# A change to a kernel

A Trainium2 kernel in Tile. Each change is traced through the code before it is run; then its result is given, and at the end why.

## The inputs

The reference program's inputs, by name, type and shape:

~~~text
x: float32 [3125, 256]
src: int32 [53125]
dst: int32 [53125]
edge_type_200: int32 [53125]
edge_weight: float32 [53125]
L0_gnn_Ws: float32 [4, 256, 64]
L0_gnn_bs: float32 [4, 64]
L0_gnn_aw: float32 [4, 129]
L0_gnn_ab: float32 [4]
L0_ffn_gate_w: float32 [256, 16]
L0_ffn_gate_b: float32 [16]
L0_ffn_w1: float32 [16, 256, 512]
L0_ffn_w2: float32 [16, 256, 512]
L0_ffn_w3: float32 [16, 512, 256]
L1_gnn_rel_emb: float32 [200, 256]
L1_gnn_weight_neighbor: float32 [256, 256]
L1_gnn_a: float32 [768, 1]
L1_gnn_W3: float32 [768, 768]
L1_gnn_loop_weight: float32 [256, 256]
L1_gnn_evolve_loop_weight: float32 [256, 256]
L1_ffn_attention_mask: float32 [8, 1, 1, 256]
L1_ffn_wr: float32 [256, 1]
L1_ffn_br: float32 [1]
L1_ffn_w1: float32 [256, 1024]
L1_ffn_b1: float32 [1024]
L1_ffn_w2: float32 [1024, 256]
L1_ffn_b2: float32 [256]
~~~

## The kernel

This version passes the check below. Parts that the changes do not touch are left out, as marked.

~~~python
from contextlib import ExitStack
import concourse.bass as bass
import concourse.tile as tile
from concourse import mybir
from concourse.bass import ds
from concourse._compat import with_exitstack
from concourse.masks import make_identity
F32 = mybir.dt.float32
BF16 = mybir.dt.bfloat16
F16 = mybir.dt.float16
I32 = mybir.dt.int32
AF = mybir.ActivationFunctionType
OP = mybir.AluOpType
AX = mybir.AxisListType
ENG = mybir.EngineType
P = 128
EPS = 1e-5
class _Kernel:
    def __init__(self, ctx, tc, a, out):
        self.ctx, self.tc, self.nc, self.a, self.out = ctx, tc, tc.nc, a, out
        self.N, self.D = a["x"].shape
        self.E = a["src"].shape[0]
        self.NT = -(-self.N // P)
        self.NP = self.NT * P
# ... lines 25 to 27 left out
        self.SC, self.SJ, self.CH = 32, 8, 8
# ... lines 29 to 43 left out
        self.half = self.N // 2
        self.main = ctx.enter_context(tc.tile_pool(name="main", bufs=1))
# ... lines 46 to 49 left out
        self.dram = ctx.enter_context(
            tc.tile_pool(name="dram", bufs=1, space=bass.MemoryType.DRAM)
        )
    def ps_a(self, name):
        return self.psum.tile([P, 1024], F32, tag="A", name=name, bufs=2)
    def ps_b(self, name):
        return self.psum.tile([P, 512], F32, tag="B", name=name, bufs=4)
    def row_bcast(self, dst, src, n, offset=0):
        ap = bass.AP(tensor=src.tensor, offset=src.offset + offset, ap=[[0, P], [1, n]])
        self.nc.sync.dma_start(dst, ap)
# ... lines 60 to 64 left out
        for ins in loads:
# ... lines 66 to 69 left out
        self.ident = c.tile([P, P], F32, name="ident")
        make_identity(nc, self.ident)
        self.ones = c.tile([P, P], F32, name="ones")
        nc.vector.memset(self.ones, 1.0)
        self.before = c.tile([P, P], F32, name="before")
# ... lines 75 to 82 left out
        nc.gpsimd.iota(iota_i, pattern=[[1, 512]], base=0, channel_multiplier=0)
        self.iota = c.tile([P, 512], F32, name="iota")
        nc.vector.tensor_copy(self.iota, iota_i)
        part_i = self.work.tile([P, 1], I32, name="part_i", bufs=1)
        nc.gpsimd.iota(part_i, pattern=[[1, 1]], base=0, channel_multiplier=1)
# ... lines 88 to 91 left out
        self.norow = c.tile([P, 1], F32, name="norow")
# ... lines 93 to 97 left out
        nc, NT = self.nc, self.NT
        self.x = self.main.tile([P, NT, self.D], F32, name="x")
        full = self.N // P
# ... lines 101 to 107 left out
    def layer_norm(self, name):
        xn = self.normed(name)
        self.norm_tiles(xn, 0, self.NT)
        return xn
    def normed(self, name):
        return self.main.tile([P, self.NT, self.D], F32, tag="xn", name=name)
    def norm_tiles(self, xn, t0, t1):
        nc = self.nc
        mv = self.work.tile([P, self.NT, 2], F32, name="ln_mv", bufs=2)
        for t in range(t0, t1):
            st = self.work.tile([P, 6], F32, name="ln_st", bufs=4)
            nc.vector.bn_stats(st, self.x[:, t, :])
            nc.vector.bn_aggr(mv[:, t, :], st)
        rs = self.work.tile([P, self.NT], F32, name="ln_rs", bufs=2)
        nc.scalar.activation(rs[:, t0:t1], mv[:, t0:t1, 1], AF.Sqrt, bias=self.eps)
        nc.vector.reciprocal(rs[:, t0:t1], rs[:, t0:t1])
        for t in range(t0, t1):
            nc.vector.tensor_scalar(
                xn[:, t, :], self.x[:, t, :], mv[:, t, 0:1], rs[:, t : t + 1],
                op0=OP.subtract, op1=OP.mult,
            )
# ... lines 129 to 138 left out
        cum = pool.tile([P, nb, cols], F32, name=f"{name}_cum")
# ... lines 140 to 145 left out
        ps = self.ps_b(f"{name}_ps")
        nc.tensor.matmul(ps[:, :nb], self.before, cnt, start=True, stop=True)
        ps2 = self.ps_b(f"{name}_ps2")
# ... lines 149 to 158 left out
        base = pool.tile([P, nb], F32, name=f"{name}_base")
# ... lines 160 to 175 left out
        rows, rest = divmod(self.E, EC)
# ... lines 177 to 188 left out
    def sort_constants(self, c):
        nc, EC, NT = self.nc, self.EC, self.NT
        NS, C, NK = self.NS, self.SC, self.NK
        def row(name, pattern, n, dt, base=0, mult=0):
# ... lines 193 to 197 left out
        J, KC = self.SJ, NK // self.CH
        with self.tc.tile_pool(name="rows", bufs=1) as rows:
# ... lines 200 to 204 left out
        self.room = c.tile([P, NT], F32, name="room")
        nc.vector.memset(self.room, float(self.tiles[0] * P // self.CH))
        nc.vector.memset(self.room[:, NT - 1 :], float(self.tiles[-1] * P // self.CH))
        self.num_p = num_p.rearrange("p (r j) -> p r j", j=J)
# ... lines 209 to 227 left out
        with self.tc.tile_pool(name=f"{name}_init", bufs=1) as pool:
# ... lines 229 to 238 left out
        with self.tc.tile_pool(name=f"{name}_init", bufs=1) as pool:
# ... lines 240 to 245 left out
    def sort_edges(self, pool, rp, name, seg, other, value, bits, tab, help, roomy):
        nc, tc, EC, NT, MT, OT = self.nc, self.tc, self.EC, self.NT, self.MT, self.OT
        NS, C, NK, CH, J = self.NS, self.SC, self.NK, self.CH, self.SJ
        KC, PT = NK // CH, P // CH
        assert CH == 8 and PT == 16
        V = tab.shape[1] // CH
        st = {}
        def tl(shape, dt, nm, at=rp, **kw):
            return at.tile(shape, dt, name=f"{name}_{nm}", **kw)
        def tmp(dt, nm="tmp"):
            return rp.tile([P, EC], dt, tag="row", name=f"{name}_{nm}", bufs=16 if roomy else 7)
        def load_in():
# ... lines 258 to 275 left out
            if bits:
                for i, (sh, m) in enumerate(((0, 2047), (11, 2047), (22, 1023))):
                    v = tmp(I32)
                    nc.vector.tensor_scalar(
                        v, vi, sh, m, op0=OP.logical_shift_right, op1=OP.bitwise_and
# ... lines 281 to 286 left out
        def places():
# ... lines 288 to 334 left out
            base = small("base")
# ... lines 336 to 341 left out
            pos = tl([P, EC], F32, "pos")
            nc.vector.tensor_scalar(pos, bf, float(NT), 8191.0, op0=OP.is_ge, op1=OP.mult)
            for b in range(NT):
# ... lines 345 to 348 left out
                cum = tmp(F32, "cum")
# ... lines 350 to 393 left out
            at = tl([P, NS, KC], F32, "at")
            for s in range(NS):
                ge = tl([P, KC, 2 * NT], F32, "ge", bufs=2)
# ... lines 397 to 414 left out
            to = tl([P, NS * KC], I32, "to", pool)
# ... lines 416 to 429 left out
            pi = tmp(I32)
# ... lines 431 to 443 left out
        sent = []
        def move(s, mp):
            pp, kp, dig, to = st["pp"], st["kp"], st["dig"], st["to"]
            ps = self.ps_b(f"{name}_mv")
            for j0 in range(0, C, J):
                t0 = s * C + j0
                hp = tl([P, P, J], F16, "hp", mp, bufs=3)
# ... lines 451 to 454 left out
                hk = tl([P, NK, J], F16, "hk", mp, bufs=2)
# ... lines 456 to 482 left out
        def load():
            nb, m = self.KB, MT // self.KB
            st["idx"] = self.main.tile([P, MT], I32, tag="idx", name=f"{name}_idx")
            st["row"] = self.main.tile([P, MT], F32, tag="row", name=f"{name}_row")
            st["val"] = self.main.tile([P, MT], F32, tag="val", name=f"{name}_val")
            wide = [self.dram.tile([MT, P], BF16, name=f"{name}_w{i}") for i in range(1 + (not bits))]
            with tc.tile_pool(name=f"{name}_back", bufs=1) as bp:
                tk = bp.tile([P, nb, P, V], F16, name=f"{name}_tk")
                rows = tab[: MT * PT, :].rearrange("(k a) (e v) -> k (a e) v", a=PT, v=V)
                for i in range(nb):
                    ld = nc.sync.dma_start(tk[:m, i], rows[i * m : (i + 1) * m])
                    for s in sent:
                        tc.add_manual_dep(
                            ld.ins, s.ins.name,
                            mybir.DependencyInfo(
                                mybir.DependencyClass.Sync, mybir.DependencyReason.DATA
                            ),
                            reason="sorted records",
                        )
                def turned(v):
                    pt = self.psum.tile([P, 1024], F16, tag="B", name=f"{name}_pt", bufs=4)
                    for i in range(nb):
                        nc.tensor.transpose(
                            pt[:, i * P : i * P + m], tk[:m, i, :, v], self.ident_h[:m, :m]
                        )
                    return pt[:, : nb * P].rearrange("p (i k) -> p i k", k=P)[:, :, :m]
                def kept(t):
                    return t.rearrange("p (i k) -> p i k", k=m)
                nc.vector.tensor_scalar(
                    kept(st["idx"]), turned(0), float(self.half), None, op0=OP.add
                )
                nc.vector.tensor_scalar(kept(st["row"]), turned(1), -1.0, None, op0=OP.add)
                for i, w in enumerate(wide):
                    wb = bp.tile([P, nb, P], BF16, name=f"{name}_wb{i}")
                    nc.vector.tensor_copy(wb[:m], tk[:m, :, :, 1 + i])
                    nc.sync.dma_start(w.rearrange("(i k) p -> k i p", k=m), wb[:m])
                if bits:
                    d = [bp.tile([P, MT], I32, name=f"{name}_d{v}") for v in range(3)]
                    for v in range(3):
                        nc.vector.tensor_copy(kept(d[v]), turned(2 + v))
                    self.join_bits(st["val"].bitcast(I32), d)
                else:
                    nc.vector.tensor_copy(kept(st["val"]), turned(2))
            st["wide"] = wide
            return st
# ... lines 528 to 549 left out
    def edges_beyond(self, name, st, table, width, near, W, message, sums):
        nc, tc, V, nv = self.nc, self.tc, st["V"], near.shape[2]
        PT = P // self.CH
# ... lines 553 to 559 left out
        with tc.If(more > 0):
            with tc.tile_pool(name=f"{name}_far", bufs=1) as pool:
                def tl(nm, shape, dt=F32):
                    return pool.tile([P] + shape, dt, name=f"{name}_{nm}")
                acc = tl("acc", [self.NB, W])
                nc.vector.memset(acc, 0.0)
                with tc.For_i(0, more) as k:
# ... lines 567 to 580 left out
                    rows = tl("rows", [width])
                    nc.gpsimd.indirect_dma_start(
                        out=rows, out_offset=None, in_=table,
                        in_offset=bass.IndirectOffsetOnAxis(ap=idx[:, 0:1], axis=0),
# ... lines 585 to 610 left out
    def edge_stages(self, pool, st, table, width, into, near, others, messages, W, sums, finish):
# ... lines 612 to 626 left out
        def gather(g, b, k, n, head, last):
            if head:
                now[b] = [spread(i, b) for i in range(len(st["wide"]))]
            rows = pool.tile([P, G, into], F32, name="rows", bufs=3)
            for j in range(n):
                nc.gpsimd.indirect_dma_start(
                    out=rows[:, j, :width], out_offset=None, in_=table,
                    in_offset=bass.IndirectOffsetOnAxis(
# ... lines 635 to 637 left out
            sh = [P, n, P]
# ... lines 639 to 643 left out
            lo = (k - self.first[b]) // 2
# ... lines 645 to 668 left out
        def add(g, b, k, n, head, last, oh, msg):
            if head:
                now["sum"] = sums2[:, b % 2 * 512 : (b % 2 + 1) * 512]
            ps = now["sum"]
# ... lines 673 to 684 left out
    def pipelined(self, stages, fill=()):
        groups, done = self.edge_groups(), {}
        fill = iter(fill)
# ... lines 688 to 696 left out
    def heads_features(self):
        nc, a, NT, D = self.nc, self.a, self.NT, self.D
        H, _, O = a["L0_gnn_Ws"].shape
        self.H, self.O = H, O
        HO, C = H * O, D // P
# ... lines 702 to 712 left out
        with self.tc.tile_pool(name="feat", bufs=2) as pool:
            w = pool.tile([P, C, HO + 2 * H], F32, name="w_feat", bufs=1)
            bias = pool.tile([P, HO + 2 * H], F32, name="b_feat", bufs=1)
# ... lines 716 to 746 left out
    def heads_edges(self, st, fill, done):
        nc, NT, H, O, G, MT = self.nc, self.NT, self.H, self.O, self.GRP, self.MT
        HO, W = H * O, self.W0
# ... lines 750 to 770 left out
        with self.tc.tile_pool(name="edge0", bufs=2) as pool:
# ... lines 772 to 804 left out
    def gate(self, pool):
        nc, a, NT, D = self.nc, self.a, self.NT, self.D
        NE = a["L0_ffn_w1"].shape[0]
        C = D // P
# ... lines 809 to 817 left out
        ends = list(range(5, NT - 4, 5)) + [NT - 2, NT]
        def done(b):
# ... lines 820 to 822 left out
            t0, t1 = ends[i - 1] if i else 0, b + 1
# ... lines 824 to 839 left out
    def experts(self, fill):
        nc, tc, a, NT, D = self.nc, self.tc, self.a, self.NT, self.D
        NE, _, HID = a["L0_ffn_w1"].shape
        C, HC = D // P, HID // P
        RT = (2 * self.NP + NE * (P - 1)) // P
        J = self.SJ
        with tc.tile_pool(name="moe", bufs=2) as pool:
            xtab, pr = self.xtab, self.logits
            ytab = self.dram.tile([P * RT, D], F32, name="ytab")
            sh = [P, NT, NE]
# ... lines 850 to 863 left out
            hot, top = [], []
            tmp = big("tmp")
            for i in range(2):
                v, ix, oh = col(f"top{i}"), col(f"ix{i}"), big(f"hot{i}")
                nc.vector.tensor_reduce(v, pr, AX.X, OP.max)
                nc.vector.tensor_tensor(tmp, pr, wide(v), op=OP.is_lt)
                nc.vector.scalar_tensor_tensor(
                    tmp, tmp, float(NE), ie, op0=OP.mult, op1=OP.add
                )
                nc.vector.tensor_reduce(ix, tmp, AX.X, OP.min)
                nc.vector.tensor_scalar(ix, ix, float(NE - 1), None, op0=OP.min)
                nc.vector.tensor_tensor(oh, ie, wide(ix), op=OP.is_equal)
                if i == 0:
                    nc.vector.scalar_tensor_tensor(
                        pr, oh, -2.0, pr, op0=OP.mult, op1=OP.add
                    )
                hot.append(oh)
                top.append(v)
            gs = col("gs")
            nc.vector.tensor_add(gs, top[0], top[1])
            nc.vector.reciprocal(gs, gs)
            for v in top:
                nc.vector.tensor_mul(v, v, gs)
            both = big("both")
            nc.vector.tensor_add(both, hot[0], hot[1])
            cum, bk = self.ranked(pool, lambda e: both[:, :, e], NE, NT, RT, "moe")
            cumv = cum.rearrange("p e t -> p t e")
            NC = 2 * NT
            ni = pool.tile([P, RT * J], I32, name="num_ri", bufs=1)
            nc.gpsimd.iota(ni, pattern=[[1, RT], [0, J]], base=0, channel_multiplier=0)
            num_r = pool.tile([P, RT, J], F16, name="num_r", bufs=1)
            nc.vector.tensor_copy(num_r.rearrange("p r j -> p (r j)"), ni)
            ti = pool.tile([P, 2, NT], I32, name="tok_i", bufs=1)
            nc.gpsimd.iota(ti, pattern=[[0, 2], [P, NT]], base=0, channel_multiplier=1)
            tok = pool.tile([P, NC], F16, name="tok", bufs=1)
            nc.vector.tensor_scalar(
                tok, ti.rearrange("p i t -> p (i t)"), -float(self.half), None, op0=OP.add
            )
            lo = pool.tile([P, NC], F16, name="lo", bufs=1)
            hi = pool.tile([P, NC], F16, name="hi", bufs=1)
            pi = pool.tile([P, NC], I32, name="place", bufs=1)
            for i in range(2):
                pos = col(f"pos{i}")
                nc.vector.tensor_mul(tmp, hot[i], cumv)
                nc.vector.tensor_reduce(pos, tmp, AX.X, OP.add)
                nc.vector.tensor_copy(pi[:, i * NT : (i + 1) * NT], pos)
            place = [pi[:, i * NT : (i + 1) * NT] for i in range(2)]
            bits = pool.tile([P, NC], I32, name="place_b", bufs=1)
            nc.vector.tensor_scalar(bits, pi, P - 1, None, op0=OP.bitwise_and)
            nc.vector.tensor_copy(lo, bits)
            bits = pool.tile([P, NC], I32, name="place_c", bufs=1)
            nc.vector.tensor_scalar(bits, pi, 7, None, op0=OP.logical_shift_right)
            nc.vector.tensor_copy(hi, bits)
            pw = self.ps_b("ps_who")
            for j0 in range(0, NC, J):
                n = min(J, NC - j0)
                hp = pool.tile([P, P, J], F16, name="who_p")
                nc.vector.tensor_tensor(
                    hp[:, :, :n], self.num_p[:, :, :n],
                    lo[:, None, j0 : j0 + n].to_broadcast([P, P, n]), op=OP.is_equal,
                )
                hk = pool.tile([P, RT, J], F16, name="who_k")
                nc.vector.tensor_tensor(
                    hk[:, :, :n], num_r[:, :, :n],
                    hi[:, None, j0 : j0 + n].to_broadcast([P, RT, n]), op=OP.is_equal,
                )
                nc.vector.tensor_tensor(
                    hk[:, :, :n], hk[:, :, :n],
                    tok[:, None, j0 : j0 + n].to_broadcast([P, RT, n]), op=OP.mult,
                )
                for j in range(n):
                    nc.tensor.matmul(
                        pw[:, :RT], hp[:, :, j], hk[:, :, j],
                        start=(j0 + j == 0), stop=(j0 + j == NC - 1),
                    )
            who = pool.tile([P, RT], I32, name="who", bufs=1)
            nc.vector.tensor_scalar(who, pw[:, :RT], float(self.half), None, op0=OP.add)
            expert = pool.tile([1, RT], I32, name="expert", bufs=1)
            nc.vector.tensor_copy(expert, bk)
            live = {}
            def come(k):
                e = self.load_values(expert[0:1, k : k + 1], ENG.SP, NE - 1)[0]
                w12 = pool.tile([P, 2, C, HID], F32, name="w12", bufs=3)
                for i, w in enumerate(("L0_ffn_w1", "L0_ffn_w2")):
# ... lines 948 to 951 left out
                w3 = pool.tile([P, HC, D], F32, name="w3", bufs=4)
# ... lines 953 to 956 left out
                nc.gpsimd.indirect_dma_start(
                    out=xg, out_offset=None, in_=xtab,
                    in_offset=bass.IndirectOffsetOnAxis(ap=who[:, k : k + 1], axis=0),
                )
                live[k] = w12, w3, self.transposed(xg, D, "x_t", evac=nc.vector.tensor_copy)
            def hidden(k):
                w12, w3, xt = live.pop(k)
                ph = self.ps_a("ps_h")
                for i in range(2):
                    for c in range(C):
                        nc.tensor.matmul(
                            ph[:, i * HID : (i + 1) * HID], xt[:, c, :], w12[:, i, c, :],
                            start=(c == 0), stop=(c == C - 1),
                        )
                hid = pool.tile([P, HID], F32, name="hid")
                nc.scalar.activation(hid, ph[:, :HID], AF.Silu)
                nc.vector.tensor_mul(hid, hid, ph[:, HID : 2 * HID])
                live[k] = w3, hid
            def turned(k):
                w3, hid = live.pop(k)
                live[k] = w3, self.transposed(hid, HID, "h_t")
            def result(k):
                w3, ht = live.pop(k)
                py = self.ps_b("ps_y")
                for c in range(HC):
                    nc.tensor.matmul(
                        py[:, :D], ht[:, c, :], w3[:, c, :], start=(c == 0), stop=(c == HC - 1)
                    )
                y = pool.tile([P, D], F32, name="y")
                nc.vector.tensor_copy(y, py[:, :D])
                nc.scalar.dma_start(ytab[k * P : (k + 1) * P, :], y)
            per = -(-len(fill) // RT)
            come(0)
            for k in range(RT + 1):
# ... lines 991 to 998 left out
                for step in fill[k * per : (k + 1) * per]:
                    step()
            for t in range(NT):
                for i in range(2):
                    yg = pool.tile([P, D], F32, name="yg", bufs=6)
                    nc.gpsimd.indirect_dma_start(
                        out=yg, out_offset=None, in_=ytab,
                        in_offset=bass.IndirectOffsetOnAxis(ap=place[i][:, t : t + 1], axis=0),
                    )
                    nc.vector.scalar_tensor_tensor(
                        self.x[:, t, :], yg, top[i][:, t : t + 1], self.x[:, t, :],
                        op0=OP.mult, op1=OP.add,
                    )
    def relations_features(self):
        nc, a, NT, D = self.nc, self.a, self.NT, self.D
        C = D // P
        R = a["L1_gnn_rel_emb"].shape[0]
        self.R, self.W1 = R, D + 1
        W3 = a["L1_gnn_W3"].shape[0]
        self.table1 = self.dram.tile([self.NP, D + 1], F32, name="table1")
# ... lines 1019 to 1025 left out
        with self.tc.tile_pool(name="rel", bufs=2) as pool:
# ... lines 1027 to 1029 left out
            self.row_bcast(av, a["L1_gnn_a"], W3)
            wv = pool.tile([P, W3 // P], F32, name="wv", bufs=1)
            for c in range(W3 // P):
                nc.vector.scalar_tensor_tensor(
                    w3[:, c, :], w3[:, c, :], 1.0, av, op0=OP.mult, op1=OP.mult,
                    accum_out=wv[:, c : c + 1],
# ... lines 1036 to 1043 left out
            for r0 in range(0, R, P):
# ... lines 1045 to 1047 left out
                pt = self.ps_b("ps_rt")
                for c in range(C):
                    nc.tensor.transpose(
                        pt[:, c * P : c * P + n], re[:n, c * P : (c + 1) * P], self.ident[:n, :n]
                    )
                    nc.vector.tensor_copy(rt[:, c, r0 : r0 + n], pt[:, c * P : c * P + n])
            for r0 in range(0, R, P):
                n = min(P, R - r0)
                pw = self.ps_b("ps_rw")
                for c in range(C):
                    nc.tensor.matmul(
                        pw[:n, :D], rt[:, c, r0 : r0 + n], wx[:, c, :D],
                        start=(c == 0), stop=(c == C - 1),
                    )
                nc.vector.tensor_copy(self.rel_w[:n, r0 // P, :D], pw[:n, :D])
                pc = self.ps_b("ps_rc")
# ... lines 1064 to 1074 left out
            ps = self.ps_b("ps_rs")
            for c in range(C):
                nc.tensor.matmul(
                    ps[:, :R], wv[:, 2 * C + c : 2 * C + c + 1].to_broadcast([P, P]), rt[:, c, :],
                    start=(c == 0), stop=(c == C - 1),
                )
            nc.vector.tensor_copy(self.rel_s, ps[:, :R])
            self.h1 = self.layer_norm("xn2")
            t1v = self.table1.rearrange("(t p) c -> p t c", p=P)
            for t0 in range(0, NT, 5):
                f = pool.tile([P, 5, D + 2], F32, name="f1")
                n = min(5, NT - t0)
                for t in range(t0, t0 + n):
                    xt = self.transposed(self.h1[:, t, :], D, "x_t")
                    pf = self.ps_b("ps_f1")
# ... lines 1090 to 1094 left out
                    nc.vector.tensor_copy(f[:, t - t0, :], pf[:, : D + 2])
                nc.vector.tensor_copy(self.near1[:, t0 : t0 + n, :], f[:, :n, D + 1 :])
                nc.sync.dma_start(t1v[:, t0 : t0 + n, :], f[:, :n, : D + 1])
    def relations_edges(self, st):
        nc, a, NT, D, R, G, MT = self.nc, self.a, self.NT, self.D, self.R, self.GRP, self.MT
        C = D // P
        W, R0 = D + 1 + R, D + 1
        def weight(al, s, t):
            nc.vector.scalar_tensor_tensor(s, s, 0.01, s, op0=OP.mult, op1=OP.max)
# ... lines 1104 to 1106 left out
        def far(pool, rows, near, val, oh):
            msg = pool.tile([P, W], F32, name="far_m1")
            s = pool.tile([P, 3], F32, name="far_s1")
            nc.vector.scalar_tensor_tensor(
                msg[:, R0:], self.iota[:, :R], val, self.rel_s,
                op0=OP.is_equal, op1=OP.mult, accum_out=s[:, 0:1],
            )
            nc.vector.tensor_add(s[:, 0:1], s[:, 0:1], near)
            nc.vector.tensor_add(s[:, 0:1], s[:, 0:1], rows[:, D:])
            weight(s[:, 1:2], s[:, 0:1], s[:, 2:3])
            nc.vector.tensor_scalar(msg[:, R0:], self.iota[:, :R], val, None, op0=OP.is_equal)
            nc.vector.tensor_copy(msg[:, :R0], rows)
            nc.vector.tensor_scalar(oh, oh, s[:, 1:2], None, op0=OP.mult)
            return msg
        self.edges_beyond("s1", st, self.table1, R0, self.near1, W, far, self.sums1)
        with self.tc.tile_pool(name="edge1", bufs=2) as pool:
# ... lines 1123 to 1126 left out
            for i, w in enumerate(("L1_gnn_loop_weight", "L1_gnn_evolve_loop_weight")):
                nc.sync.dma_start(lw[:, :, i, :], a[w].rearrange("(c p) d -> p c d", p=P))
            def messages(k, n, rows, near, oh):
                s = pool.tile([P, 3, G], F32, name="s1")
                nc.vector.tensor_add(s[:, 0, :n], near[:, :n, 0], rows[:, :n, D])
                weight(s[:, 1, :n], s[:, 0, :n], s[:, 2, :n])
                sh = [P, n, R]
                nc.vector.tensor_tensor(
                    rows[:, :n, R0:], self.numbers[:, None, :R].to_broadcast(sh),
                    st["val"][:, k : k + n, None].to_broadcast(sh), op=OP.is_equal,
# ... lines 1137 to 1142 left out
                return ow, rows
            def finish(t, acc):
                pt = self.ps_b("ps_cnt")
                rc = [(r0, min(P, R - r0)) for r0 in range(0, R, P)]
                ct = pool.tile([P, len(rc), P], F32, name="ct")
                for i, (r0, n) in enumerate(rc):
                    nc.tensor.transpose(
                        pt[:n, i * P : (i + 1) * P], acc[:, R0 + r0 : R0 + r0 + n], self.ident
                    )
                    nc.scalar.copy(ct[:n, i, :], pt[:n, i * P : (i + 1) * P])
                pr = self.ps_b("ps_rel")
                for i, (r0, n) in enumerate(rc):
                    nc.tensor.matmul(
                        pr[:, : D + 1], ct[:n, i, :], self.rel_w[:n, i, :],
                        start=(i == 0), stop=(i == len(rc) - 1),
                    )
                ht = self.transposed(self.h1[:, t, :], D, "x_t")
                pw = self.ps_b("ps_loop")
                for c in range(C):
                    nc.tensor.matmul(
                        pw[:, : 2 * D], ht[:, c, :], lw[:, c].rearrange("p i d -> p (i d)"),
                        start=(c == 0), stop=(c == C - 1),
                    )
                xt = self.x[:, t, :]
                v = pool.tile([P, D], F32, name="agg")
                nc.vector.tensor_add(v, acc[:, :D], pr[:, :D])
                nc.vector.scalar_tensor_tensor(xt, v, 0.0, xt, op0=OP.max, op1=OP.add)
                has = pool.tile([P, 2], F32, name="has")
                nc.vector.tensor_scalar(has[:, 0:1], pr[:, D : D + 1], 0.0, None, op0=OP.is_gt)
                nc.vector.tensor_scalar(has[:, 1:2], pr[:, D : D + 1], 0.0, None, op0=OP.is_le)
                for i in range(2):
                    nc.vector.scalar_tensor_tensor(
# ... lines 1175 to 1288 stand in the diff
        nc = self.nc
        self.ones_row = self.main.tile([P, self.EC], F32, name="ones_row")
        nc.vector.memset(self.ones_row, 1.0)
        tab0, tab1 = self.edge_table("s0", 5), self.edge_table("s1", 3)
        tc = self.tc
        with tc.tile_pool(name="sort_c", bufs=1) as consts:
            self.sort_constants(consts)
            with tc.tile_pool(name="sort0", bufs=1) as pool:
                with tc.tile_pool(name="rank0", bufs=1) as rank:
                    ranking, steps, load = self.sort_edges(
                        pool, rank, "s0", a["src"], a["dst"], a["edge_weight"], True, tab0,
                        nc.gpsimd, True,
                    )
                    for _ in ranking:
                        pass
                self.load_x()
                with tc.tile_pool(name="move0", bufs=1) as moves:
                    for step in steps:
                        step(moves)
                self.sums0 = self.zero_sums("sums0", self.D + a["L0_gnn_Ws"].shape[0])
                self.sums1 = self.zero_sums("sums1", self.D + 1 + a["L1_gnn_rel_emb"].shape[0])
            self.heads_features()
            st = load()
            with tc.tile_pool(name="sort1", bufs=1) as pool:
                with tc.tile_pool(name="rank1", bufs=1) as rank:
                    ranking, steps, load = self.sort_edges(
                        pool, rank, "s1", a["dst"], a["src"], a["edge_type_200"], False, tab1,
                        nc.vector, False,
                    )
                    self.heads_edges(st, ranking, self.gate(pool))
# ... lines 1319 to 1326 stand in the diff
_INS = [
    "x", "src", "dst", "edge_type_200", "edge_weight",
    "L0_gnn_Ws", "L0_gnn_bs", "L0_gnn_aw", "L0_gnn_ab",
    "L0_ffn_gate_w", "L0_ffn_gate_b", "L0_ffn_w1", "L0_ffn_w2", "L0_ffn_w3",
    "L1_gnn_rel_emb", "L1_gnn_weight_neighbor", "L1_gnn_a", "L1_gnn_W3",
    "L1_gnn_loop_weight", "L1_gnn_evolve_loop_weight",
    "L1_ffn_wr", "L1_ffn_br", "L1_ffn_w1", "L1_ffn_b1", "L1_ffn_w2", "L1_ffn_b2",
]
_OUTS = [((3125, 256), "float32")]
def kernel(**inputs):
    import numpy as _np
    import concourse.bacc as _bacc
    import concourse.tile as _tile
    from concourse import mybir as _mybir
    from concourse.bass_utils import run_bass_kernel_spmd as _run
    nc = _bacc.Bacc("TRN2", target_bir_lowering=False, num_devices=1)
    arrays, args = {}, {}
    for name in _INS:
        v = _np.ascontiguousarray(inputs[name])
        arrays[f"in_{name}_dram"] = v
        args[name] = nc.dram_tensor(
            f"in_{name}_dram", v.shape, _mybir.dt.from_np(v.dtype), kind="ExternalInput"
        ).ap()
    outs = []
    for i, (shape, dtype) in enumerate(_OUTS):
        dt = _mybir.dt.from_np(_np.dtype(dtype))
        outs.append(nc.dram_tensor(f"out_{i}_dram", shape, dt, kind="ExternalOutput").ap())
# ... lines 1354 to 1358 left out
~~~

## The check

Each version is built for the chip and then run in the instruction-level simulator with its race detector on. The run must end, and the outputs must be finite and agree with the reference within bounds. A version can fail by a data race, a semaphore race, a deadlock, NaN or inf, wrong values, a read of memory that it has not written, or a refusal by the build. The simulator fills memory that was never written with NaN and refuses most reads of bytes that still belong to an earlier tile. Tile gives a tile its slot at its first write; tiles of one tag take their slots in the order in which the code first writes them, while other ready work may be reordered; a deadlock over slots is found when the kernel is built. The race detector takes semaphore waits and drains, with what follows from them, as order. Queue order serves between TensorE's matmuls and transposes, except in the row-tile case below; on another engine it does not order a compute instruction's write after an earlier compute instruction's read, whatever the distance. It also counts as data races, when nothing orders them, two engines on one PSUM bank and 32-partition quadrant, reads included; two matmuls from different row tiles of one tiling mode into one bank and quadrant; and two Pool instructions in which different Q7 cores both read or both write the same 16 partitions, the cores being counted from each operand's start partition. A wait on an engine's compute instruction covers its earlier compute instructions. Most reads of SBUF or PSUM bytes last written under another tensor's name are refused, padding included.

## Change 1, to the kernel above

~~~diff
--- before.py
+++ after.py
@@ -1175,114 +1175,276 @@
                         xt, pw[:, i * D : (i + 1) * D], has[:, i : i + 1], xt,
                         op0=OP.mult, op1=OP.add,
                     )
+                self.route(t)
             others = [(self.pcols[:, 1 + i : 2 + i], self.rel_p[:, i]) for i in range(-(-R // P))]
             self.pipelined(self.edge_stages(
                 pool, st, self.table1, R0, W, near, others, messages, W, self.sums1, finish
             ))
+    def router(self, pool):
+        nc, tc, a, N, NT, D = self.nc, self.tc, self.a, self.N, self.NT, self.D
+        HID = a["L1_ffn_w1"].shape[1]
+        C, HC, J = D // P, HID // P, self.SJ
+        w1 = pool.tile([P, C, HID], F32, name="w1")
+        nc.sync.dma_start(w1, a["L1_ffn_w1"].rearrange("(c p) h -> p c h", p=P))
+        w2 = pool.tile([P, HC, D], F32, name="w2")
+        nc.sync.dma_start(w2, a["L1_ffn_w2"].rearrange("(c p) d -> p c d", p=P))
+        b2 = pool.tile([P, D], F32, name="b2")
+        self.row_bcast(b2, a["L1_ffn_b2"], D)
+        wr = pool.tile([P, D], F32, name="wr")
+        self.row_bcast(wr, a["L1_ffn_wr"], D)
+        br = pool.tile([P, 1], F32, name="br")
+        self.row_bcast(br, a["L1_ffn_br"], 1)
+        b1r = pool.tile([HC, P], F32, name="b1r")
+        nc.sync.dma_start(b1r, a["L1_ffn_b1"].rearrange("(c p) -> c p", p=P))
+        pb = self.ps_b("ps_b1")
+        nc.tensor.transpose(pb[:, :HC], b1r, self.ident[:HC, :HC])
+        b1 = pool.tile([P, HC], F32, name="b1")
+        nc.vector.tensor_copy(b1, pb[:, :HC])
+        self.ffn_w = w1, w2, b1, b2
+        self.wc = wc = pool.tile([P, NT], F32, name="wc")
+        self.ztab = self.dram.tile([self.NP, 2 * D + 1], F32, name="ztab")
+        zv = self.ztab.rearrange("(t p) c -> p t c", p=P)
+        self.kept = []
+        z = self.h1
+        ends = list(range(4, NT - 4, 4)) + [NT - 3, NT]
+        full = N // P
+        def route(b):
+            if b + 1 not in ends:
+                return
+            i = ends.index(b + 1)
+            t0, t1 = ends[i - 1] if i else 0, b + 1
+            self.norm_tiles(z, t0, t1)
+            for t in range(t0, t1):
+                junk = pool.tile([P, D], F32, name="junk", bufs=2)
+                nc.vector.scalar_tensor_tensor(
+                    junk, z[:, t, :], 1.0, wr, op0=OP.mult, op1=OP.mult,
+                    accum_out=wc[:, t : t + 1],
+                )
+            nc.vector.tensor_scalar(wc[:, t0:t1], wc[:, t0:t1], br, None, op0=OP.add)
+            nc.sync.dma_start(zv[:, t0:t1, :D], z[:, t0:t1, :])
+            nc.sync.dma_start(zv[:, t0:t1, 2 * D], wc[:, t0:t1])
+            nc.vector.tensor_add(
+                self.x[:, t0:t1, :], self.x[:, t0:t1, :], z[:, t0:t1, :]
+            )
+            nc.sync.dma_start(zv[:, t0:t1, D : 2 * D], self.x[:, t0:t1, :])
+            e = min(t1, full)
+            self.kept.append(nc.sync.dma_start(
+                self.out[t0 * P : e * P, :].rearrange("(t p) d -> p t d", p=P),
+                self.x[:, t0:e, :],
+            ))
+            if e < t1:
+                self.kept.append(
+                    nc.sync.dma_start(self.out[e * P :, :], self.x[: N - e * P, e, :])
+                )
+        self.route = route
+    def chosen(self, pool, kk):
+        nc, NT, J, wc = self.nc, self.NT, self.SJ, self.wc
+        KT = -(-kk // P)
+        def tl(nm, shape, dt=F32, **kw):
+            return pool.tile([P] + shape, dt, name=nm, **kw)
+        ji, jf = tl("dig_i", [16], I32), tl("dig_f", [16])
+        nc.gpsimd.iota(ji, pattern=[[1, 16]], base=0, channel_multiplier=0)
+        nc.vector.tensor_copy(jf, ji)
+        one = tl("one_i", [1], I32)
+        nc.vector.memset(one, 1)
+        top = tl("top_i", [1], I32)
+        nc.vector.tensor_scalar(top, one, 31, None, op0=OP.logical_shift_left)
+        def number(nm, d):
+            n = d.shape[1]
+            m = tl(nm, [n], I32)
+            nc.vector.tensor_scalar(m, d, 8, -1, op0=OP.is_lt, op1=OP.mult)
+            nc.vector.tensor_tensor(m, m, top.to_broadcast([P, n]), op=OP.bitwise_or)
+            nc.vector.scalar_tensor_tensor(
+                m, d, 28, m, op0=OP.logical_shift_left, op1=OP.bitwise_xor
+            )
+            return m
+        nc.vector.scalar_tensor_tensor(
+            wc[:, NT - 1 :], self.norow, -3.4028235e38, wc[:, NT - 1 :], op0=OP.mult, op1=OP.add
+        )
+        at = None
+        sh = [P, 16, NT]
+        for r in range(8):
+            shift = 28 - 4 * r
+            if r == 0:
+                low = number("low0", ji)
+                nc.vector.memset(low.bitcast(F32)[:, 0:1], -3.4028235e38)
+            else:
+                low = tl("low", [16], I32, bufs=2)
+                nc.vector.scalar_tensor_tensor(
+                    low, ji, shift, at.to_broadcast([P, 16]),
+                    op0=OP.logical_shift_left, op1=OP.bitwise_xor,
+                )
+            ge = tl("ge", [16, NT], bufs=2)
+            nc.vector.tensor_tensor(
+                ge, wc[:, None, :].to_broadcast(sh),
+                low.bitcast(F32)[:, :, None].to_broadcast(sh), op=OP.is_ge,
+            )
+            n = tl("ge_n", [16], bufs=2)
+            nc.vector.tensor_reduce(n, ge, AX.X, OP.add)
+            ps = self.ps_b("ps_ge")
+            nc.tensor.matmul(ps[:, :16], self.ones, n, start=True, stop=True)
+            ok = tl("ge_ok", [16], bufs=2)
+            nc.vector.scalar_tensor_tensor(
+                ok, ps[:, :16], float(kk), jf, op0=OP.is_ge, op1=OP.mult
+            )
+            d = tl("ge_d", [1], I32, bufs=2)
+            nc.vector.tensor_reduce(d, ok, AX.X, OP.max)
+            if r == 0:
+                at = number("at0", d)
+            else:
+                to = tl("at", [1], I32, bufs=2)
+                nc.vector.scalar_tensor_tensor(
+                    to, d, shift, at, op0=OP.logical_shift_left, op1=OP.bitwise_xor
+                )
+                at = to
+        least = at.bitcast(F32)
+        both = tl("both", [2, NT])
+        nc.vector.tensor_scalar(both[:, 0, :], wc, least, None, op0=OP.is_equal)
+        nc.vector.tensor_scalar(both[:, 1, :], wc, least, None, op0=OP.is_gt)
+        ps = self.ps_b("ps_eq")
+        nc.tensor.matmul(
+            ps[:, : 2 * NT], self.ones, both.rearrange("p i t -> p (i t)"), start=True, stop=True
+        )
+        ps2 = self.ps_b("ps_eq2")
+        nc.tensor.matmul(ps2[:, :NT], self.before, both[:, 0, :], start=True, stop=True)
+        cum, room = tl("eq_cum", [NT]), tl("eq_room", [1])
+        nc.vector.tensor_tensor_scan(
+            cum, self.ones_row[:, :NT], ps[:, :NT], 0.0, op0=OP.mult, op1=OP.add
+        )
+        nc.vector.tensor_sub(cum, cum, ps[:, :NT])
+        nc.vector.tensor_reduce(room, ps[:, NT : 2 * NT], AX.X, OP.add)
+        nc.vector.tensor_scalar(room, room, -1.0, float(kk), op0=OP.mult, op1=OP.add)
+        nc.vector.tensor_add(cum, cum, ps2[:, :NT])
+        sel = tl("sel", [NT])
+        nc.vector.scalar_tensor_tensor(
+            sel, cum, room, both[:, 0, :], op0=OP.is_lt, op1=OP.mult
+        )
+        nc.vector.tensor_add(sel, sel, both[:, 1, :])
+        nc.vector.tensor_tensor_scan(
+            cum, self.ones_row[:, :NT], sel, 0.0, op0=OP.mult, op1=OP.add
+        )
+        ps = self.ps_b("ps_sel")
+        nc.tensor.matmul(ps[:, 0:1], self.before, cum[:, NT - 1 :], start=True, stop=True)
+        pos = tl("pos", [NT])
+        nc.vector.tensor_scalar(pos, cum, ps[:, 0:1], 8191.0, op0=OP.add, op1=OP.subtract)
+        pi = tl("pos_i", [NT], I32)
+        nc.vector.tensor_mul(pos, pos, sel)
+        nc.vector.tensor_scalar(pi, pos, 8190.0, None, op0=OP.add)
+        lo, hi = tl("pos_lo", [NT], F16), tl("pos_hi", [NT], F16)
+        for t, v, s, op in ((lo, "a", P - 1, OP.bitwise_and), (hi, "b", 7, OP.logical_shift_right)):
+            bits = tl(f"pos_{v}", [NT], I32)
+            nc.vector.tensor_scalar(bits, pi, s, None, op0=op)
+            nc.vector.tensor_copy(t, bits)
+        num_p, tok = self.numbers_16
+        pw = self.ps_b("ps_whom")
+        for j0 in range(0, NT, J):
+            n = min(J, NT - j0)
+            hp = tl("whom_p", [P, J], F16, bufs=2)
+            nc.vector.tensor_tensor(
+                hp[:, :, :n], num_p[:, :, :n], lo[:, None, j0 : j0 + n].to_broadcast([P, P, n]),
+                op=OP.is_equal,
+            )
+            hk = tl("whom_k", [KT, J], F16, bufs=2)
+            nc.vector.tensor_tensor(
+                hk[:, :, :n], num_p[:, :KT, :n],
+                hi[:, None, j0 : j0 + n].to_broadcast([P, KT, n]), op=OP.is_equal,
+            )
+            nc.vector.tensor_tensor(
+                hk[:, :, :n], hk[:, :, :n],
+                tok[:, None, j0 : j0 + n].to_broadcast([P, KT, n]), op=OP.mult,
+            )
+            for j in range(n):
+                nc.tensor.matmul(
+                    pw[:, :KT], hp[:, :, j], hk[:, :, j],
+                    start=(j0 + j == 0), stop=(j0 + j == NT - 1),
+                )
+        whom = tl("whom", [KT], I32)
+        nc.vector.tensor_scalar(whom, pw[:, :KT], float(self.half), None, op0=OP.add)
+        return whom
+    def numbers_of_16(self, pool):
+        nc, NT, J = self.nc, self.NT, self.SJ
+        i = pool.tile([P, P * J], I32, name="num_i")
+        nc.gpsimd.iota(i, pattern=[[1, P], [0, J]], base=0, channel_multiplier=0)
+        num = pool.tile([P, P, J], F16, name="num_16")
+        nc.vector.tensor_copy(num.rearrange("p r j -> p (r j)"), i)
+        i = pool.tile([P, NT], I32, name="tok_i")
+        nc.gpsimd.iota(i, pattern=[[P, NT]], base=0, channel_multiplier=1)
+        tok = pool.tile([P, NT], F16, name="tok_16")
+        nc.vector.tensor_scalar(tok, i, -float(self.half), None, op0=OP.add)
+        self.numbers_16 = num, tok
     def depths(self):
-        nc, a, N, NT, D = self.nc, self.a, self.N, self.NT, self.D
+        nc, tc, a, N, NT, D = self.nc, self.tc, self.a, self.N, self.NT, self.D
         HID = a["L1_ffn_w1"].shape[1]
         C, HC = D // P, HID // P
         kk = max(1, int(0.5 * N))
         kk = kk - 1 if kk > 1 else 1
-        with self.tc.tile_pool(name="ffn", bufs=2) as pool:
-            w1 = pool.tile([P, C, HID], F32, name="w1", bufs=1)
-            nc.sync.dma_start(w1, a["L1_ffn_w1"].rearrange("(c p) h -> p c h", p=P))
-            w2 = pool.tile([P, HC, D], F32, name="w2", bufs=1)
-            nc.sync.dma_start(w2, a["L1_ffn_w2"].rearrange("(c p) d -> p c d", p=P))
-            b2 = pool.tile([P, D], F32, name="b2", bufs=1)
-            self.row_bcast(b2, a["L1_ffn_b2"], D)
-            wr = pool.tile([P, D], F32, name="wr", bufs=1)
-            self.row_bcast(wr, a["L1_ffn_wr"], D)
-            br = pool.tile([P, 1], F32, name="br", bufs=1)
-            self.row_bcast(br, a["L1_ffn_br"], 1)
-            b1r = pool.tile([HC, P], F32, name="b1r", bufs=1)
-            nc.sync.dma_start(b1r, a["L1_ffn_b1"].rearrange("(c p) -> c p", p=P))
-            pb = self.ps_b("ps_b1")
-            nc.tensor.transpose(pb[:, :HC], b1r, self.ident[:HC, :HC])
-            b1 = pool.tile([P, HC], F32, name="b1", bufs=1)
-            nc.vector.tensor_copy(b1, pb[:, :HC])
-            z = self.layer_norm("xn3")
-            wc = pool.tile([P, NT], F32, name="wc", bufs=1)
-            for t in range(NT):
-                junk = pool.tile([P, D], F32, name="junk")
-                nc.vector.scalar_tensor_tensor(
-                    junk, z[:, t, :], 1.0, wr, op0=OP.mult, op1=OP.mult,
-                    accum_out=wc[:, t : t + 1],
-                )
-            nc.vector.tensor_scalar(wc, wc, br, None, op0=OP.add)
-            wrow = pool.tile([P, NT * P], F32, name="wrow", bufs=1)
-            for t in range(0, NT, 4):
-                n = min(4, NT - t)
-                pw = self.ps_b("ps_row")
-                for i in range(n):
-                    nc.tensor.transpose(
-                        pw[:, i * P : (i + 1) * P],
-                        wc[:, t + i : t + i + 1].to_broadcast([P, P]), self.ident,
-                    )
-                nc.scalar.copy(wrow[:, t * P : (t + n) * P], pw[:, : n * P])
-            after = pool.tile([P, P], F32, name="after", bufs=1)
-            nc.gpsimd.affine_select(
-                out=after, in_=self.ones, compare_op=OP.is_ge, fill=0.0, base=-1,
-                pattern=[[-1, P]], channel_multiplier=1,
-            )
-            rank = pool.tile([P, NT, 4], F32, name="rank", bufs=1)
-            nc.vector.memset(rank, 0.0)
-            for t in range(NT):
-                w = wc[:, t : t + 1]
-                lo, hi = t * P, min(N, (t + 1) * P)
-                for i, (s, e, op) in enumerate(((0, lo, OP.is_ge), (lo, N, OP.is_gt))):
-                    if e > s:
-                        cmp = pool.tile([P, N], mybir.dt.bfloat16, name="cmp")
-                        nc.vector.tensor_scalar(
-                            cmp[:, s:e], wrow[:, s:e], w, None, op0=op, op1=OP.add,
-                            accum_out=rank[:, t, i : i + 1],
+        KT = -(-kk // P)
+        w1, w2, b1, b2 = self.ffn_w
+        with self.tc.tile_pool(name="whom", bufs=1) as pool:
+            self.numbers_of_16(pool)
+            whom = self.chosen(pool, kk)
+            with self.tc.tile_pool(name="ffn", bufs=2) as pool:
+                rows, sent = {}, []
+                for t in range(KT):
+                    rows[t] = pool.tile([P, 2 * D + 1], F32, name="zx", bufs=KT)
+                    nc.gpsimd.indirect_dma_start(
+                        out=rows[t], out_offset=None, in_=self.ztab,
+                        in_offset=bass.IndirectOffsetOnAxis(ap=whom[:, t : t + 1], axis=0),
+                    )
+                for t0 in range(0, KT, 4):
+                    nt = min(4, KT - t0)
+                    n = min(nt * P, kk - t0 * P)
+                    zt = pool.tile([P, C, 512], F32, name="zt4")
+                    for c in range(C):
+                        pz = self.ps_b("ps_z")
+                        for i in range(nt):
+                            nc.tensor.transpose(
+                                pz[:, i * P : (i + 1) * P], rows[t0 + i][:, c * P : (c + 1) * P],
+                                self.ident,
+                            )
+                        nc.scalar.copy(zt[:, c, : nt * P], pz[:, : nt * P])
+                    h = pool.tile([P, HC, 512], F32, name="h4")
+                    for f in range(HC):
+                        ph = self.ps_b("ps_hid")
+                        for c in range(C):
+                            nc.tensor.matmul(
+                                ph[:, :n], w1[:, c, f * P : (f + 1) * P], zt[:, c, :n],
+                                start=(c == 0), stop=(c == C - 1),
+                            )
+                        nc.scalar.activation(
+                            h[:, f, :n], ph[:, :n], AF.Gelu_apprx_tanh, bias=b1[:, f : f + 1]
                         )
-                eq = pool.tile([P, P], F32, name="eq")
-                nc.vector.scalar_tensor_tensor(
-                    eq[:, : hi - lo], wrow[:, lo:hi], w, after[:, : hi - lo],
-                    op0=OP.is_equal, op1=OP.mult, accum_out=rank[:, t, 2:3],
-                )
-            cf = pool.tile([P, NT], F32, name="cf", bufs=1)
-            nc.vector.tensor_reduce(cf, rank, AX.X, OP.add)
-            nc.vector.scalar_tensor_tensor(cf, cf, float(kk), wc, op0=OP.is_lt, op1=OP.mult)
-            for t0 in range(0, NT, 4):
-                nt = min(4, NT - t0)
-                zt = pool.tile([P, C, 512], F32, name="zt4")
-                for c in range(C):
-                    pz = self.ps_b("ps_z")
                     for i in range(nt):
-                        nc.tensor.transpose(
-                            pz[:, i * P : (i + 1) * P], z[:, t0 + i, c * P : (c + 1) * P], self.ident
+                        t = t0 + i
+                        m = min(P, kk - t * P)
+                        py = self.ps_b("ps_out")
+                        for f in range(HC):
+                            nc.tensor.matmul(
+                                py[:m, :D], h[:, f, i * P : i * P + m], w2[:, f, :],
+                                start=(f == 0), stop=(f == HC - 1),
+                            )
+                        o = pool.tile([P, D], F32, name="o", bufs=3)
+                        nc.vector.tensor_add(o[:m], py[:m, :D], b2[:m])
+                        nc.vector.scalar_tensor_tensor(
+                            o[:m], o[:m], rows[t][:m, 2 * D :], rows[t][:m, D : 2 * D],
+                            op0=OP.mult, op1=OP.add,
                         )
-                    nc.scalar.copy(zt[:, c, : nt * P], pz[:, : nt * P])
-                h = pool.tile([P, HC, 512], F32, name="h4")
-                for f in range(HC):
-                    ph = self.ps_b("ps_hid")
-                    for c in range(C):
-                        nc.tensor.matmul(
-                            ph[:, : nt * P], w1[:, c, f * P : (f + 1) * P], zt[:, c, : nt * P],
-                            start=(c == 0), stop=(c == C - 1),
+                        d = nc.gpsimd.indirect_dma_start(
+                            out=self.out, in_=o[:m], in_offset=None,
+                            out_offset=bass.IndirectOffsetOnAxis(ap=whom[:m, t : t + 1], axis=0),
                         )
-                    nc.scalar.activation(
-                        h[:, f, : nt * P], ph[:, : nt * P], AF.Gelu_apprx_tanh, bias=b1[:, f : f + 1]
-                    )
-                for i in range(nt):
-                    t = t0 + i
-                    py = self.ps_b("ps_out")
-                    for f in range(HC):
-                        nc.tensor.matmul(
-                            py[:, :D], h[:, f, i * P : (i + 1) * P], w2[:, f, :],
-                            start=(f == 0), stop=(f == HC - 1),
-                        )
-                    o = pool.tile([P, D], F32, name="o", bufs=3)
-                    nc.vector.tensor_add(o, py[:, :D], b2)
-                    nc.vector.scalar_tensor_tensor(
-                        o, o, cf[:, t : t + 1], z[:, t, :], op0=OP.mult, op1=OP.add
-                    )
-                    nc.vector.tensor_add(o, o, self.x[:, t, :])
-                    n = min(P, N - t * P)
-                    nc.sync.dma_start(self.out[t * P : t * P + n, :], o[:n, :])
+                        for s in self.kept:
+                            tc.add_manual_dep(
+                                d.ins, s.ins.name,
+                                mybir.DependencyInfo(
+                                    mybir.DependencyClass.Sync, mybir.DependencyReason.DATA
+                                ),
+                                reason="rows that are replaced",
+                            )
+                        if sent:
+                            tc.declare_no_dep(d.ins, group="out_sent", reason="other nodes")
+                        tc.add_to_no_dep_group("out_sent", d.ins)
+                        sent.append(d)
     def run(self):
         a = self.a
         self.constants()
@@ -1319,8 +1481,10 @@
                 with tc.tile_pool(name="move1", bufs=1) as moves:
                     self.experts([lambda f=f: f(moves) for f in steps])
         self.relations_features()
-        self.relations_edges(load())
-        self.depths()
+        with self.tc.tile_pool(name="route", bufs=1) as pool:
+            self.router(pool)
+            self.relations_edges(load())
+            self.depths()
 @with_exitstack
 def kernel_body(ctx: ExitStack, tc: tile.TileContext, a: dict, out: bass.AP):
     _Kernel(ctx, tc, a, out).run()
~~~

### Trace

1. The hunks, in order.
 - `finish` gains `self.route(t)` at its end, after the update of `self.x[:, t, :]`.
 - `router` is new. It loads weights into pool "route" (bufs=1), computes `b1` through one PSUM tag-B tile, allocates `wc` [P, NT] and DRAM `ztab` [NP, 2D+1], sets `z = self.h1`, and defines `route(b)`.
 - `chosen` is new: a radix-16 search for the kk-th largest `wc`, then compaction into `whom` [P, KT] I32.
 - `numbers_of_16` is new: F16 tables.
 - `depths` is rewritten: gather kk rows from `ztab`, run the FFN, scatter to `out`.
 - `run` opens pool "route" around `router`, `relations_edges(load())` and `depths`.

2. Sizes. `_OUTS` gives N=3125, D=256, so NT=25, NP=3200, full=24 and N-24*128=53. kk=1562, then 1561. KT=ceil(1561/128)=13, and the last tile has 1561-1536=25 rows.

3. `ends = list(range(4, 21, 4)) + [22, 25]` is [4,8,12,16,20,22,25]. The groups are 0-4, 4-8, 8-12, 12-16, 16-20, 20-22, 22-25, so every tile falls in one group. At b=24, t0=22, t1=25, e=24: `out[2816:3072]` comes from x[:,22:24], then `out[3072:, :]` comes from `self.x[:53, 24, :]`. All 3125 rows are written.

4. Does `route` overwrite `h1` while `finish` still needs it? `z = self.h1`, and `finish(t)` reads `self.h1[:, t, :]` through `transposed` before `route(t)`. At b=3 the norm writes tiles 0 to 3, whose `finish` calls were all traced before. Later finishes read later tiles. Finish order must be ascending; the pipelined body is left out, but `ends` in `gate` uses the same device with b. The dependency on reads is Tile's, on one tile name. The far pass receives `near1` and `table1`, and `edge_stages` receives `near` and `table1`, not h1. This closes.

5. Is `x` final for tile t when `norm_tiles(z, t0, t1)` reads it? The preceding line writes `xt` with the loop weights, before `self.route(t)`. Yes. `norm_tiles` writes `mv[:, t, :]` and `rs[:, t0:t1]` only in its range and reads that range. No unwritten byte is read.

6. `wc[:, t:t+1]` is written by `accum_out`, then br is added over t0:t1. The sum over D=256 in F32 is the old form. Rows 53 to 127 of tile 24: x's padding is initialised in left-out lines of `load_x`, and the old version normalised the same tiles. Finite padding gives finite `wc`; `norow` times -3.4e38 then lowers it. If `norow` is 1 on padding, the sum is about -3.4028235e38 (rounding keeps -FLT_MAX or nearby), no overflow for |wc| below half an ulp.

7. DMA into `ztab`: `zv[:, t0:t1, :D]`, column `2*D`, and D:2D, so all 513 columns over all 3200 rows are written. Column 2D has one 4-byte run per descriptor; legal. Is `zv[:, t0:t1, 2*D]` shape [P, n], matching `wc[:, t0:t1]`? Yes. The z DMA reads z, and `tensor_add` then reads z and writes x: no conflict. The later x DMAs read x after the add. `out` gets z+x, which matches the old result when cf=0: `o*0 + z`, then + x. For a chosen row the new value is o*wc+(z+x). Equal.

8. The `chosen` ordering. Digit d<8: m = -1 | top = -1, xor d<<28 gives 0xFFFFFFFF ^ (d<<28). For d=0 this is 0xFFFFFFFF, a NaN pattern, replaced for `low0[0]` by -FLT_MAX. For d=7: 0x8FFFFFFF, a small negative. d=1: 0xEFFFFFFF, a large negative. For d=8: m = 0 | 0x80000000, xor 8<<28 = 0. d=15: 0x80000000 ^ 0xF0000000 = 0x70000000. Ascending, as wanted.
 - `is_lt` with `mult` by -1 computes in fp32 and writes int32 -1 or 0: exact. The shift with xor is in raw-bit mode.
 - For d=0 as the answer, `at` would be a NaN pattern, but 1561 real values lie above -FLT_MAX's neighbourhood: with ordinary data d is around 7 or 8 near the median, and the digit search takes the largest.

9. Later rounds: `at ^ (j << shift)`. For negative `at`, the lower bits are ones and xor by larger j lowers the magnitude, so the value ascends. For positive `at` they are zeros and the value ascends too. At d=7, `low` candidates start at 0x8FFFFFFF. The round r=1 shift is 24; j=0 keeps `at`, so ok holds at digit 0. Can d=15 candidates be NaN? 0x70000000 with j=15 is 0x7F000000, finite; NaN arises only if `at`'s top bits are 0x7F8 or above, which needs values that large. `max` over digits of `ok*jf` is right because counts fall monotonically; -0.0 patterns appear in no candidate except 0x80000000 in the last round, where is_ge treats it as 0. Fine.

10. The scalar and tensor operands: `scalar_tensor_tensor(m, d, 28, m, shift, xor)` has an immediate integer shift amount, and `d` is int32. `top.to_broadcast([P, n])`, `at.to_broadcast([P,16])` are [P,1] broadcasts. `ge_d` is written as int32 by a max reduction of F32 values up to 15: exact. `tensor_scalar(m, d, 8, -1, is_lt, mult)` on int32 has small values.
 - `number("at0", d)` uses tags "low0" and "at0" separately. bufs=2 for "at": `to` reads the previous `at` while writing the next slot, so two are live. `low` and `ge` rotate after their last reader. No slot cycle.

11. `memset(low.bitcast(F32)[:, 0:1], ...)`: does the bitcast view keep its owner's name? It is the same tile, and `join_bits(st["val"].bitcast(I32), d)` uses the same form.

12. Compaction. `ps` tags B have four slots; `ps_eq` and `ps_eq2` live together, then `ps_sel`, then `ps_whom`: under four. `cum` subtracts `ps[:, :NT]` from the inclusive scan, then adds the partition prefix: column-major exclusive rank of ties. The second scan over sel runs along the row; `before` times the row totals in `cum[:, 24:]` gives earlier partitions' count. pos = inclusive + earlier - 8191; times sel plus 8190 gives rank-1 for chosen, 8190 otherwise. 8190>>7 = 63, above KT=13, so unmatched in `hk`. Each slot 0 to 1560 is matched once. The write-dtype and single-PSUM-input rules: each Vector line has one PSUM tensor; `ps[:, 0:1]` is a pointer scalar. `num_p[:, :KT, :n]` has values r. `tok` spans -1562 to 1637 in F16, exact below 2048. Unfilled slots give 0 + 1562, a valid row.

13. The space: pool "whom" holds num_i 4 KiB, num_16 2 KiB, `hp` 2x2 KiB, `ge` 2x1600 B. "ffn" holds zx 13x2052 B = 26.7 KB, zt4 2x4 KiB, h4 2xHCx2 KiB. The old pool carried wrow 12.8 KB and cmp 12.5 KB. Pool "route" now overlaps "edge1": w1 and w2 are each HID-sized (C·HID·4 = 2048·HC/2 B·2), perhaps 4 to 8 KiB apiece. The total cannot be formed from the printed lines.

14. Names `load` and `st`: pool "route" opens before `load()`; `main` tags are unaffected. `self.ones_row` [P, EC] is read `[:, :25]`; EC is left out but covers E/128 edges.

15. Ordering of `out`. The kept plain DMAs write rows; the scatters overwrite chosen ones. Each scatter `d` gets Sync deps on every `s` in `kept`, 8 in all. Scatter pairs are put in a no-dep group: could two hit one row? The ranks are unique and `whom[:m]` excludes the padding slots of tile 12, so the rows are disjoint. Would a detector count the pair by the whole `out`? Scatter bounds by actual index are disjoint rows. The gather reads of `ztab` depend on its writers through Tile, on one DRAM tile.

16. Reads of `rows[t]` in the last tile: all 128 slots are gathered, so the transposes read written bytes. `zt[:, c, :n]` with n=25 at t0=12. `h[:, f, i*P : i*P+m]` reads within n: 0 to 25 written. `py[:m]`, `o[:m]`, `b2[:m]` are all written. For t0=0, n=512.

17. Weighing. The riskiest new accesses are the unordered scatters against each other, closed by unique ranks and `whom[:m]`, and against the plain rows of `out`, closed by the `kept` loop with `Sync`. The in-place reuse of `h1` closes through `finish`'s earlier read. Remaining doubt: the space of "route" beside "edge1" and the builder's view of the no-dep group. The forecast is a pass.

Verdict before the run: it passes the check (chance of passing: 69 in 100).

### Result

The version passed the check. It also gave the right result on a Trainium2 chip.

## Why change 1 passed

A near version produced NaN or inf:

~~~text
NonfiniteError: low0_17297 has 3200 nan elements, 6.25%
~~~

From that version to this one:

~~~diff
--- before.py
+++ after.py
@@ -1268,4 +1268,5 @@
             if r == 0:
                 low = number("low0", ji)
+                nc.vector.memset(low.bitcast(F32)[:, 0:1], -3.4028235e38)
             else:
                 low = tl("low", [16], I32, bufs=2)
~~~

The easiest place to break is the first digit of the search in `chosen`. For digit 0, `number("low0", ji)` yields -1 OR the sign bit, XOR 0, which is 0xFFFFFFFF. Read through `low.bitcast(F32)`, that pattern is NaN. The line `nc.vector.memset(low.bitcast(F32)[:, 0:1], -3.4028235e38)` replaces it with the lowest finite float before the comparison reads it. The other first-round patterns, from 0xEFFFFFFF for digit 1 to 0x70000000 for digit 15, are finite.

The near version lacks only that line. Its message names `low0` and 6.25 percent, one of 16 columns. The count 3200 is 128 partitions times NT=25: column 0 as the `is_ge` operand broadcast to `sh`, not the 2048 stored elements.

The deciding rule, that a NaN on the way fails, comes from the message and the stated check. On a chip without the line the choice should likely not change: digit 0's result is multiplied by `jf`, which is 0 there, whatever the comparison gives (not run).

The other main risks close in code. `finish` reads `h1[:, t, :]` before `self.route(t)` overwrites it, distinct ranks with `whom[:m]` keep the scatters apart, and the `self.kept` loop orders them after the plain writes to `out`.

The trace in hindsight. The forecast was right. Step 8 decided it: it derived 0xFFFFFFFF for digit 0 and named the memset that replaces it, though step 17 ranked the scatters as riskiest instead.

Step 8 is false in "d is around 7 or 8 near the median": those two digits cover only magnitudes below about 2.5e-29. A kk-th value of ordinary size between -2 and 2 gives digit 4 or 11. Digit 0 stays out of reach, so the step's conclusion stands.

Step 9 is false in "only if `at`'s top bits are 0x7F8 or above": `at` = 0x7F000000 already yields 0x7F900000, a NaN, at digit 9 of round 2. It still needs a kk-th value near 1.7e38.

Step 13 is false in "C·HID·4 = 2048·HC/2 B·2": with C=2 and HID=128·HC it is 1024·HC bytes. Its "perhaps 4 to 8 KiB" was a guess.

Steps 4 (finish order), 6 (padding) and 14 (`EC`) rested on left-out lines. The pass settles the doubts over space and over the no-dep group for this build.

To carry over. When integer bit patterns are built and then read as floats, work out the extreme digits by hand and check that any NaN pattern is overwritten before the first float read, even where its result is later multiplied by zero.
